# A change to a kernel

A Trainium2 kernel in Tile for eight cores. Each change is traced through the code before it is run; then its result is given, and at the end why.

## The inputs

From the reference program:

~~~python
kernel_name = 'mk_seq_preln_d1_jaxref_r8_61f6dc'
_drawn_inputs = setup_float32
def setup_float32(seed: int=0):
    np.random.seed(seed)
    _w = jnp.asarray
    def _L0_attn_setup():
        import jax, jax.numpy as jnp
        import numpy as np
        N_HEADS = 16
        HEAD_DIM = 64
        ROPE_THETA = 10000.0
        EPS = 1e-06
        def _rmsnorm(x, w):
            rms = jnp.sqrt(jnp.mean(jnp.square(x), axis=-1, keepdims=True) + EPS)
            return x / rms * w
        def _rope(x, cos, sin):
            x1, x2 = jnp.split(x, 2, axis=-1)
            return jnp.concatenate([x1 * cos - x2 * sin, x1 * sin + x2 * cos], axis=-1)
        key = jax.random.key(0)
        ks = jax.random.split(key, 3)
        B, T, C = (2, 256, 128)
        x = jax.random.normal(ks[0], (B, T, C), dtype=jnp.float32)
        wqkv = jax.random.normal(ks[1], (3 * N_HEADS * HEAD_DIM, C), dtype=jnp.float32) * C ** (-0.5)
        wo = jax.random.normal(ks[2], (C, N_HEADS * HEAD_DIM), dtype=jnp.float32) * (N_HEADS * HEAD_DIM) ** (-0.5)
        q_norm_w = jnp.ones((HEAD_DIM,), dtype=jnp.float32)
        k_norm_w = jnp.ones((HEAD_DIM,), dtype=jnp.float32)
        return {'x': x, 'wqkv': wqkv, 'wo': wo, 'q_norm_w': q_norm_w, 'k_norm_w': k_norm_w}
    _L0_attn_in = _L0_attn_setup()
    def _L0_ffn_setup():
        import math
        import jax, jax.numpy as jnp
        import numpy as np
        NUM_EXPERTS = 16
        TOP_K = 2
        CAPACITY_FACTOR = 1.25
        key = jax.random.key(0)
        k1, k2, k3, k4 = jax.random.split(key, 4)
        d, dff, E = (128, 512, NUM_EXPERTS)
        x = jax.random.normal(k1, (4, 256, d), dtype=jnp.float32)
        router_w = jax.random.normal(k2, (E, d), dtype=jnp.float32) * d ** (-0.5)
        router_b = jnp.zeros((E,), dtype=jnp.float32)
        w1 = jax.random.normal(k3, (E, d, dff), dtype=jnp.float32) * 0.02
        b1 = jnp.zeros((E, dff), dtype=jnp.float32)
        w2 = jax.random.normal(k4, (E, dff, d), dtype=jnp.float32) * 0.02
        b2 = jnp.zeros((E, d), dtype=jnp.float32)
        return {'x': x, 'router_w': router_w, 'router_b': router_b, 'w1': w1, 'b1': b1, 'w2': w2, 'b2': b2}
    _L0_ffn_in = _L0_ffn_setup()
    _d = {'L0_attn_x': _L0_attn_in['x'], 'L0_attn_wqkv': _L0_attn_in['wqkv'], 'L0_attn_wo': _L0_attn_in['wo'], 'L0_attn_q_norm_w': _L0_attn_in['q_norm_w'], 'L0_attn_k_norm_w': _L0_attn_in['k_norm_w'], 'L0_ffn_router_w': _L0_ffn_in['router_w'], 'L0_ffn_router_b': _L0_ffn_in['router_b'], 'L0_ffn_w1': _L0_ffn_in['w1'], 'L0_ffn_b1': _L0_ffn_in['b1'], 'L0_ffn_w2': _L0_ffn_in['w2'], 'L0_ffn_b2': _L0_ffn_in['b2']}
    _x0 = _d['L0_attn_x']
    _d['L0_attn_x'] = jax.random.normal(jax.random.fold_in(jax.random.key(0), 1), (8, 512, 128), dtype=_x0.dtype)
    del _x0
    return _d
def setup_float32(seed=0):
    import zlib
    import numpy as np
    out = dict(_drawn_inputs(seed))
    spreads = {'L0_attn_q_norm_w': (1.0, 0.2),
     'L0_attn_k_norm_w': (1.0, 0.2),
     'L0_ffn_router_b': (0.0, 0.294),
     'L0_ffn_b1': (0.0, 0.455),
     'L0_ffn_b2': (0.0, 0.1)}
    factors = {}
    for name, (base, spread) in spreads.items():
        noise = np.random.default_rng([zlib.crc32(name.encode()), seed]).standard_normal(out[name].shape)
        drawn = base * np.exp(spread * noise) if base else spread * noise
        out[name] = jnp.asarray(drawn.astype(out[name].dtype))
    for name, factor in factors.items():
        out[name] = (out[name] * factor).astype(out[name].dtype)
    return out
def setup_inputs():
    return {k: jnp.asarray(v).astype(jnp.bfloat16) for k, v in setup_float32(0).items()}
~~~

## The kernel

This version passes the check below.

~~~python
import numpy as np
import ml_dtypes
import concourse.bass as bass
import concourse.tile as tile
from concourse import mybir
BF = mybir.dt.bfloat16
F32 = mybir.dt.float32
ALU = mybir.AluOpType
ACTF = mybir.ActivationFunctionType
AX = mybir.AxisListType
T, C, H, D, E, F = 512, 128, 16, 64, 16, 512
NT = T // 128
CAP = 640
def input_shard_spec():
    return {"L0_attn_x": (("core_a", "core_b", "hbm"), None, None)}
def _consts():
    p = np.arange(128)
    ident = np.eye(128)
    blk = (p[:, None] // 32 == p[None, :] // 32) / 64.0
    tri = (p[None, :] >= p[:, None]).astype(np.float64)
    su = (p[:, None] < p[None, :]).astype(np.float64)
    ones = np.ones((128, 128))
    ind = (p[:, None] // 32 == np.arange(4)[None, :]) / 64.0
    pad = np.zeros((128, 4))
    inv = 1.0 / 10000.0 ** (np.arange(0, 64, 2, dtype=np.float32) / 64)
    fr = np.arange(T, dtype=np.float32)[None, :] * inv[p % 32][:, None]
    allc = np.concatenate([ident, blk, tri, su, ones, ind, pad, np.cos(fr), np.sin(fr)], 1)
    return allc.astype(ml_dtypes.bfloat16)
def kernel(tc: tile.TileContext, ins: dict, outs: list) -> None:
    nc = tc.nc
    x, wqkv, wo = ins["L0_attn_x"], ins["L0_attn_wqkv"], ins["L0_attn_wo"]
    qw, kw = ins["L0_attn_q_norm_w"], ins["L0_attn_k_norm_w"]
    rw, rb = ins["L0_ffn_router_w"], ins["L0_ffn_router_b"]
    w1, b1, w2, b2 = ins["L0_ffn_w1"], ins["L0_ffn_b1"], ins["L0_ffn_w2"], ins["L0_ffn_b2"]
    out = outs[0]
    cb_d = nc.inline_tensor(_consts(), name="kconst_bf")
    rm_d = nc.inline_tensor(np.tril(np.ones((8, 8), np.float32), -1), name="kconst_rank")
    idf_d = nc.inline_tensor(np.eye(128, dtype=np.float32), name="kconst_idf")
    from contextlib import ExitStack
    ET = mybir.EngineType
    with ExitStack() as st:
        cp = st.enter_context(tc.sbuf_pool(name="const", bufs=1))
        wk = st.enter_context(tc.sbuf_pool(name="work", bufs=2))
        st.enter_context(tc.manual_schedule(engines={ET.PE, ET.Activation, ET.DVE, ET.Pool}))
        ps = ExitStack()
        ps_s = ps.enter_context(tc.psum_pool(name="ps_s", bufs=2))
        ps_o = ps.enter_context(tc.psum_pool(name="ps_o", bufs=1))
        ps_m = ps.enter_context(tc.psum_pool(name="ps_m", bufs=2))
        V, S, P, X = nc.vector, nc.scalar, nc.gpsimd, nc.tensor
        xs = cp.tile([128, NT, C], BF, name="xs")
        nc.sync.dma_start(out=xs[:], in_=x.rearrange("b (p j) c -> p (b j) c", j=NT))
        wrow = cp.tile([4, 32], BF, name="wrow")
        S.dma_start(out=wrow[0:2, :], in_=qw.rearrange("(h i) -> h i", h=2))
        S.dma_start(out=wrow[2:4, :], in_=kw.rearrange("(h i) -> h i", h=2))
        S.preload_act_table_set("natural_log_exp_and_others")
        cb = cp.tile([128, 648], BF, name="cb")
        nc.sync.dma_start(out=cb[:], in_=cb_d[:, 0:648])
        cs = cp.tile([128, 1024], BF, name="cs")
        nc.sync.dma_start(out=cs[:], in_=cb_d[:, 648:648 + 1024])
        wqk = cp.tile([128, 4, 2, 2, C], BF, name="wqk")
        def load_qk(g):
            for n in range(2):
                for h in range(2):
                    src = wqkv[1024 * n + 256 * g:1024 * n + 256 * g + 256, :].rearrange("(j h i) c -> h j i c", j=4, h=2)[h]
                    nc.sync.dma_start(out=wqk[:, g, n, h, :], in_=src)
        load_qk(0)
        wvs = cp.tile([128, 8, C], BF, name="wvs")
        nc.sync.dma_start(out=wvs[:], in_=wqkv[2048:3072, :].rearrange("(n p) c -> p n c", p=128))
        for g in range(1, 4):
            load_qk(g)
        wosb = cp.tile([128, 8, 128], BF, name="wosb")
        nc.sync.dma_start(out=wosb[:], in_=wo.rearrange("c (n e) -> c n e", e=128))
        b1sb = cp.tile([64, 128], BF, name="b1sb")
        nc.sync.dma_start(out=b1sb[:], in_=b1.rearrange("e (k f) -> (e k) f", f=128))
        idf = cp.tile([128, 128], F32, name="idf")
        nc.sync.dma_start(out=idf[:], in_=idf_d[:, :])
        rwsb = cp.tile([16, C], BF, name="rwsb")
        nc.sync.dma_start(out=rwsb[:], in_=rw[:, :])
        rbs = cp.tile([1, E], BF, name="rbs")
        nc.sync.dma_start(out=rbs[:], in_=rb.rearrange("(o e) -> o e", o=1))
        b2sb = cp.tile([16, 128], BF, name="b2sb")
        nc.sync.dma_start(out=b2sb[:], in_=b2[:, :])
        w1sb = cp.tile([128, E, F], BF, name="w1sb")
        w2sb = cp.tile([128, E, 4, C], BF, name="w2sb")
        for q in range(4):
            nc.sync.dma_start(out=w1sb[:, 4 * q:4 * q + 4], in_=w1.rearrange("e d f -> d e f")[:, 4 * q:4 * q + 4])
            nc.sync.dma_start(out=w2sb[:, 4 * q:4 * q + 4], in_=w2.rearrange("e (k p) d -> p e k d", p=128)[:, 4 * q:4 * q + 4])
        ident, blk, tri, su, ones = (cb[:, 128 * i:128 * i + 128] for i in range(5))
        cos, sin = cs[:, 0:512], cs[:, 512:1024]
        va = cp.tile([128, NT, H, 65], BF, name="va")
        P.memset(va[:, :, :, 64:65], 1.0)
        st6 = wk.tile([128, NT, 6], F32, name="l1st")
        mv = wk.tile([128, NT, 2], F32, name="l1mv")
        rs = wk.tile([128, NT], F32, name="l1rs")
        for t in range(NT):
            V.bn_stats(out=st6[:, t, :], in_=xs[:, t, :])
        for t in range(NT):
            V.bn_aggr(out=mv[:, t, :], in_=st6[:, t, :])
        S.activation(out=rs[:], in_=mv[:, :, 1], func=ACTF.Ln, bias=1e-5)
        S.activation(out=rs[:], in_=rs[:], func=ACTF.Exp, scale=-0.5)
        wexp = cp.tile([4, 4, 32], BF, name="wexp")
        V.tensor_copy(wexp[:], wrow[:].unsqueeze(1).broadcast_to([4, 4, 32]))
        wf = cp.tile([128, 4], F32, name="wf")
        pr = ps_m.tile([128, 4], F32, name="m")
        X.matmul(pr[:], wexp[:].rearrange("k j i -> k (j i)"), ident[0:4, 0:4], start=True, stop=True)
        xn = cp.tile([128, NT, C], BF, name="xn")
        for t in range(NT):
            (V if t < 3 else P).tensor_scalar(out=xn[:, t, :], in0=xs[:, t, :], scalar1=mv[:, t, 0:1], scalar2=rs[:, t:t + 1], op0=ALU.subtract, op1=ALU.mult)
        V.tensor_copy(wf[:], pr[:])
        tab = cp.tile([128, 4, 2, 512], BF, name="tab")
        def table(eng, i):
            tr, hf = ((cos, 0), (sin, 1), (sin, 0), (cos, 1))[i]
            for n in range(2):
                eng.tensor_scalar(out=tab[:, i, n, :], in0=tr, scalar1=wf[:, 2 * n + hf:2 * n + hf + 1], scalar2=0.125 if n == 0 else 1.0, op0=ALU.mult, op1=ALU.mult)
        wqT = cp.tile([128, 4, 2, 2, 128], BF, name="wqT")
        def trans_qk(g, evac):
            pw = ps_m.tile([128, 512], BF, name="m")
            for n in range(4):
                X.transpose(pw[:, 128 * n:128 * n + 128], wqk[:, g, n // 2, n % 2, :], ident)
            evac(wqT[:, g].rearrange("c n h m -> c (n h m)"), pw[:])
        xT = cp.tile([128, T], BF, name="xT")
        pt = ps_m.tile([128, 512], BF, name="m")
        for t in range(NT):
            X.transpose(pt[:, 128 * t:128 * t + 128], xn[:, t, :], ident)
        V.tensor_copy(xT[:].rearrange("c (p j) -> c j p", j=NT), pt[:].rearrange("c (j p) -> c j p", j=NT))
        trans_qk(0, S.copy)
        table(P, 1)
        table(V, 0)
        table(V, 2)
        table(V, 3)
        wvT = cp.tile([128, 1024], BF, name="wvT")
        def trans_v(b, evac):
            pw = ps_m.tile([128, 512], BF, name="m")
            for n in range(4):
                X.transpose(pw[:, 128 * n:128 * n + 128], wvs[:, 4 * b + n, :], ident)
            evac(wvT[:, 512 * b:512 * b + 512], pw[:])
        def v_proj(t, b, evac):
            pv = ps_m.tile([128, 512], F32, name="m")
            X.matmul(pv[:], xT[:, 128 * t:128 * t + 128], wvT[:, 512 * b:512 * b + 512], start=True, stop=True)
            evac(va[:, t, 8 * b:8 * b + 8, 0:64], pv[:].rearrange("p (h d) -> p h d", d=64))
        woT = cp.tile([128, 8, 128], BF, name="woT")
        rwT = cp.tile([128, 16], F32, name="rwT")
        b1T = cp.tile([128, 64], F32, name="b1T")
        def trans_wo(b, evac):
            pw = ps_m.tile([128, 512], BF, name="m")
            for n in range(4):
                X.transpose(pw[:, 128 * n:128 * n + 128], wosb[:, 4 * b + n, :], ident)
            evac(woT[:, 4 * b:4 * b + 4].rearrange("c n e -> c (n e)"), pw[:])
        def trans_small():
            pr = ps_m.tile([128, 16], BF, name="m")
            X.transpose(pr[:], rwsb[:], ident[0:16, 0:16])
            V.tensor_copy(rwT[:], pr[:])
            pr = ps_m.tile([128, 64], BF, name="m")
            X.transpose(pr[:], b1sb[:], ident[0:64, 0:64])
            V.tensor_copy(b1T[:], pr[:])
        oT = cp.tile([128, 8, T], BF, name="oT")
        RAa = cp.tile([128, 4, 2, 512], BF, name="RAa")
        RBa = cp.tile([128, 4, 2, 512], BF, name="RBa")
        offs = [0, 512, 896, 1152]
        G = [dict() for _ in range(4)]
        def proj(g, hf, evq, evk):
            d = G[g]
            qkx = d["qk%d" % hf] = wk.tile([128, 2, 512], BF, name="qk%d" % hf)
            for n, ev in enumerate((evq, evk)):
                pq = ps_m.tile([128, 512], F32, name="m")
                X.matmul(pq[:], wqT[:, g, n, hf, :], xT[:], start=True, stop=True)
                ev(qkx[:, n, :], pq[:])
        def square(g, hf):
            d = G[g]
            sq = d["sq%d" % hf] = wk.tile([128, 2, 512], BF, name="sq%d" % hf)
            V.tensor_mul(sq[:], d["qk%d" % hf][:], d["qk%d" % hf][:])
        def rope(g):
            d = G[g]
            A, B = d["qk0"], d["qk1"]
            d["t"] = ta, tb, td, te = [wk.tile([128, 2, 512], BF, name=nm) for nm in ("ta", "tb", "td", "te")]
            P.tensor_mul(tb[:], B[:], tab[:, 1])
            V.tensor_mul(ta[:], A[:], tab[:, 0])
            V.tensor_mul(td[:], A[:], tab[:, 2])
            V.tensor_mul(te[:], B[:], tab[:, 3])
        def ssq(g, n):
            d = G[g]
            d["p%d" % n] = pss = ps_m.tile([128, 512], F32, name="m")
            for hf in range(2):
                X.matmul(pss[:], blk, d["sq%d" % hf][:, n, :], start=hf == 0, stop=hf == 1)
        def ln(g, n):
            d = G[g]
            if n == 0:
                d["ln"] = wk.tile([128, 2, 512], F32, name="ln")
            S.activation(out=d["ln"][:, n, :], in_=d["p%d" % n][:], func=ACTF.Ln, bias=1e-6)
        def rstd(g):
            d = G[g]
            d["rr"] = wk.tile([128, 2, 512], BF, name="rr")
            S.activation(out=d["rr"][:], in_=d["ln"][:], func=ACTF.Exp, scale=-0.5)
        def fin_a(g):
            d = G[g]
            ta, tb, td, te = d["t"]
            V.tensor_add(td[:], td[:], te[:])
        def fin_b(g, eng):
            ta, tb, td, te = G[g]["t"]
            eng.tensor_sub(ta[:], ta[:], tb[:])
        def fin_c(g):
            d = G[g]
            ta, tb, td, te = d["t"]
            V.tensor_mul(RBa[:, g], td[:], d["rr"][:])
            V.tensor_mul(RAa[:, g], ta[:], d["rr"][:])
        def score(g, j, hp):
            d = G[g]
            if j == 0 and hp == 0:
                d["pT"] = wk.tile([128, 4, 1280], BF, name="pT")
            pT = d["pT"]
            w = T - 128 * j
            sp = ps_s.tile([128, 2, 512], F32, name="s")
            for hf, R in enumerate((RBa, RAa)):
                for u in range(2):
                    b = 32 * (2 * hp + u)
                    X.matmul(sp[:, u, 0:w], R[b:b + 32, g, 1, 128 * j:128 * j + 128], R[b:b + 32, g, 0, 128 * j:T], start=hf == 0, stop=hf == 1, tile_position=(b, 0))
            S.activation(out=pT[:, 2 * hp:2 * hp + 2, offs[j]:offs[j] + w], in_=sp[:, :, 0:w], func=ACTF.Exp)
        def sel(g, j):
            v = G[g]["pT"][:, :, offs[j]:offs[j] + 128]
            P.affine_select(out=v, in_=v, pattern=[[0, 4], [1, 128]], compare_op=ALU.is_ge, fill=0.0, base=0, channel_multiplier=-1)
        def pv(g, i):
            d = G[g]
            if i == 0:
                d["ob"] = wk.tile([128, 4, 4, 64], BF, name="ob")
            if i % 2 == 0:
                d["po"] = ps_o.tile([128, 2, 512], F32, name="o")
            pov = d["po"][:, :, 0:260].rearrange("p u (h d) -> p u h d", d=65)
            for h in range(4):
                for j in range(i + 1):
                    o = offs[j] + 128 * (i - j)
                    X.matmul(pov[:, i % 2, h, :], d["pT"][:, h, o:o + 128], va[:, j, 4 * g + h, :], start=j == 0, stop=j == i)
        def norm(g, ip):
            d = G[g]
            pov = d["po"][:, :, 0:260].rearrange("p u (h d) -> p u h d", d=65)
            rd = wk.tile([128, 2, 4], F32, name="rd")
            V.reciprocal(rd[:], pov[:, :, :, 64])
            V.tensor_mul(d["ob"][:, 2 * ip:2 * ip + 2], pov[:, :, :, 0:64], rd[:].unsqueeze(3).broadcast_to([128, 2, 4, 64]))
        def pvt(g, ip, last=False):
            d = G[g]
            pt = ps_m.tile([128, 2, 256], BF, name="m")
            for i in range(2):
                for n in range(2):
                    X.transpose(pt[:, n, 128 * i:128 * i + 128], d["ob"][:, 2 * ip + i, 2 * n:2 * n + 2, :].rearrange("p h d -> p (h d)"), ident)
            V.tensor_copy(oT[:, 2 * g:2 * g + 2, 256 * ip:256 * ip + 256], pt[:])
        vc, sc = V.tensor_copy, S.copy
        d = G[0]
        for hf in range(2):
            d["qk%d" % hf] = wk.tile([128, 2, 512], BF, name="qk%d" % hf)
            d["sq%d" % hf] = wk.tile([128, 2, 512], BF, name="sq%d" % hf)
        pab = [ps_s.tile([128, 2, 512], F32, name="s") for _ in range(2)]
        for hf in range(2):
            for n in range(2):
                X.matmul(pab[hf][:, n, :], wqT[:, 0, n, hf, :], xT[:], start=True, stop=True)
        S.copy(d["qk0"][:], pab[0][:])
        S.activation(out=d["sq1"][:], in_=pab[1][:], func=ACTF.Square)
        V.tensor_copy(d["qk1"][:], pab[1][:])
        S.activation(out=d["sq0"][:], in_=d["qk0"][:], func=ACTF.Square)
        rope(0)
        trans_qk(1, vc)
        ssq(0, 0)
        ssq(0, 1)
        ln(0, 0)
        ln(0, 1)
        rstd(0)
        fin_a(0)
        fin_b(0, V)
        fin_c(0)
        trans_v(0, sc)
        proj(1, 0, sc, sc)
        for g in range(4):
            nx, pvg, pj = g < 3, g > 0, g < 2
            score(g, 0, 0)
            if g == 0:
                proj(1, 1, vc, vc)
                square(1, 0)
                square(1, 1)
            elif nx:
                ssq(g + 1, 0)
                rope(g + 1)
            score(g, 0, 1)
            if nx and g:
                ssq(g + 1, 1)
                ln(g + 1, 0)
                ln(g + 1, 1)
                fin_b(g + 1, P)
            sel(g, 0)
            if g == 0:
                v_proj(0, 0, sc)
                v_proj(1, 0, vc)
            score(g, 1, 0)
            if pvg:
                pv(g - 1, 0)
                pv(g - 1, 1)
                norm(g - 1, 0)
            if g == 0:
                ssq(1, 0)
                ssq(1, 1)
                ln(1, 0)
                ln(1, 1)
                rope(1)
                fin_b(1, P)
            score(g, 1, 1)
            sel(g, 1)
            if nx:
                rstd(g + 1)
                fin_a(g + 1)
            if g == 0:
                trans_qk(2, vc)
                v_proj(2, 0, sc)
                v_proj(3, 0, vc)
            score(g, 2, 0)
            if pvg:
                pv(g - 1, 2)
            if nx:
                fin_c(g + 1)
            score(g, 2, 1)
            sel(g, 2)
            if pvg:
                pv(g - 1, 3)
                norm(g - 1, 1)
                pvt(g - 1, 0)
            if pj:
                proj(g + 2, 0, sc, vc)
                square(g + 2, 0)
            score(g, 3, 0)
            if pj:
                proj(g + 2, 1, sc, vc)
                square(g + 2, 1)
            score(g, 3, 1)
            sel(g, 3)
            if g == 0:
                trans_v(1, sc)
                trans_qk(3, vc)
            if g == 1:
                trans_wo(0, vc)
                trans_wo(1, sc)
                trans_small()
            if g in (0, 1):
                for t in range(2):
                    v_proj(2 * g + t, 1, (sc, vc)[t])
            if pvg:
                pvt(g - 1, 1)
        px = ps_m.tile([128, NT, C], F32, name="m")
        pv(3, 0)
        pv(3, 1)
        norm(3, 0)
        for t in range(NT):
            for n in range(6):
                X.matmul(px[:, t, :], oT[:, n, t:T:NT], woT[:, n, :], start=n == 0 and t == 0, stop=False)
        pv(3, 2)
        pv(3, 3)
        norm(3, 1)
        pvt(3, 0)
        pvt(3, 1)
        x2 = cp.tile([128, NT, C], F32, name="x2")
        xn2 = cp.tile([128, NT, C], F32, name="xn2")
        st6 = wk.tile([128, NT, 6], F32, name="l2st")
        mv = wk.tile([128, NT, 2], F32, name="l2mv")
        rs = wk.tile([128, NT], F32, name="l2rs")
        for t in range(NT):
            for n in range(6, 8):
                X.matmul(px[:, t, :], oT[:, n, t:T:NT], woT[:, n, :], start=False, stop=n == 7 and t == NT - 1)
        for t in range(NT):
            V.tensor_add(x2[:, t, :], px[:, t, :], xs[:, t, :])
            V.bn_stats(out=st6[:, t, :], in_=x2[:, t, :])
            V.bn_aggr(out=mv[:, t, :], in_=st6[:, t, :])
        S.activation(out=rs[:], in_=mv[:, :, 1], func=ACTF.Ln, bias=1e-5)
        S.activation(out=rs[:], in_=rs[:], func=ACTF.Exp, scale=-0.5)
        for t in range(NT):
            (V if t < 3 else P).tensor_scalar(out=xn2[:, t, :], in0=x2[:, t, :], scalar1=mv[:, t, 0:1], scalar2=rs[:, t:t + 1], op0=ALU.subtract, op1=ALU.mult)
        x2Tf = cp.tile([128, T], F32, name="x2Tf")
        x2T = cp.tile([128, T], BF, name="x2T")
        pt = ps_m.tile([128, 512], F32, name="m")
        for t in range(NT):
            X.transpose(pt[:, 128 * t:128 * t + 128], xn2[:, t, :], idf[:])
        S.copy(x2T[:], pt[:])
        V.tensor_copy(x2Tf[:], pt[:])
        ps.close()
        ps_h = st.enter_context(tc.psum_pool(name="ps_h", bufs=4))
        ps_y = st.enter_context(tc.psum_pool(name="ps_y", bufs=2))
        ps_r = st.enter_context(tc.psum_pool(name="ps_r", bufs=2))
        HT = {}
        def up(e, k):
            if k == 0:
                HT[e] = wk.tile([128, 4, T], BF, name="hT")
            ph = ps_h.tile([128, 512], F32, name="h")
            X.matmul(ph[:], w1sb[:, e, 128 * k:128 * k + 128], x2T[:], start=True, stop=True)
            S.activation(out=HT[e][:, k, :], in_=ph[:], func=ACTF.Gelu, bias=b1T[:, 4 * e + k:4 * e + k + 1])
        PY = {}
        def down(e, t):
            if t == 0:
                PY[e] = ps_y.tile([128, NT, C], F32, name="y")
            for k in range(4):
                X.matmul(PY[e][:, t, :], HT[e][:, k, 128 * t:128 * t + 128], w2sb[:, e, k, :], start=k == 0, stop=k == 3)
        def accum(e):
            for t in range(NT):
                V.scalar_tensor_tensor(out=acc[:, t, :], in0=PY[e][:, t, :], scalar=gt[:, t, e:e + 1], in1=acc[:, t, :], op0=ALU.mult, op1=ALU.add)
        pl = ps_r.tile([128, NT, E], F32, name="r")
        for t in range(NT):
            X.matmul(pl[:, t, :], ones[0:1, :], rbs[:], start=True, stop=False)
            X.matmul(pl[:, t, :], x2Tf[:, 128 * t:128 * t + 128], rwT[:], start=False, stop=True)
        lg = cp.tile([128, NT, E], F32, name="lg")
        V.tensor_copy(lg[:], pl[:])
        m8 = cp.tile([128, NT, 8], F32, name="m8")
        for t in range(NT):
            V.max(out=m8[:, t, :], in_=lg[:, t, :])
        mask = cp.tile([128, NT, E], BF, name="mask")
        V.tensor_tensor(out=mask[:], in0=lg[:], in1=m8[:, :, 1:2].broadcast_to([128, NT, E]), op=ALU.is_ge)
        lsh = cp.tile([128, NT, E], F32, name="lsh")
        V.tensor_sub(lsh[:], lg[:], m8[:, :, 0:1].broadcast_to([128, NT, E]))
        pe_ = cp.tile([128, NT, E], F32, name="pe_")
        S.activation(out=pe_[:], in_=lsh[:], func=ACTF.Exp)
        for k in range(4):
            up(0, k)
        pc = ps_r.tile([128, E], F32, name="r")
        for t in range(NT):
            X.matmul(pc[:], ones, mask[:, t, :], start=t == 0, stop=t == NT - 1)
        cnt = cp.tile([128, E], F32, name="cnt")
        V.tensor_copy(cnt[:], pc[:])
        pid = nc.gpsimd.partition_id()
        rmask = cp.tile([128, 8], F32, name="rmask")
        nc.gpsimd.dma_start(out=rmask[:], in_=rm_d[bass.ds(pid, 1), :].broadcast_to([128, 8]))
        call = cp.tile([128, 8, E], F32, name="call")
        with tc.collective(replica_groups=[list(range(8))], shared_outs=[call[:]], sems=1) as cc:
            (recv,) = cc.sems
            inc = cc.remote_dma_broadcast_einops(call[:], cnt[:], remote_sem=recv, repeat="R p f -> S p R f")
            cc.wait_inc(recv, inc, acquire=[call[:]])
        pp = ps_r.tile([128, NT, E], F32, name="r")
        for t in range(NT):
            for u in range(NT):
                X.matmul(pp[:, t, :], su, mask[:, u, :], start=u == 0, stop=t == 0 and u == NT - 1)
            for u in range(t):
                X.matmul(pp[:, t, :], ident, mask[:, u, :], start=False, stop=u == t - 1)
        pos = cp.tile([128, NT, E], F32, name="pos")
        V.tensor_copy(pos[:], pp[:])
        pm = cp.tile([128, NT, E], F32, name="pm")
        V.tensor_mul(pm[:], pe_[:], mask[:])
        den = cp.tile([128, NT], F32, name="den")
        V.reduce_sum(out=den[:], in_=pm[:], axis=AX.X)
        for k in range(4):
            up(1, k)
        for t in range(NT):
            down(0, t)
        cm = cp.tile([128, 8, E], F32, name="cm")
        V.tensor_mul(cm[:], call[:], rmask[:].unsqueeze(2).broadcast_to([128, 8, E]))
        off = cp.tile([128, E], F32, name="off")
        V.reduce_sum(out=off[:], in_=cm[:].rearrange("p r e -> p e r"), axis=AX.X)
        V.tensor_add(pos[:], pos[:], off[:].unsqueeze(1).broadcast_to([128, NT, E]))
        gt = cp.tile([128, NT, E], F32, name="gt")
        V.scalar_tensor_tensor(out=gt[:], in0=pos[:], scalar=float(CAP), in1=pm[:], op0=ALU.is_lt, op1=ALU.mult)
        ks = cp.tile([128, NT], F32, name="ks")
        V.reduce_sum(out=ks[:], in_=gt[:], axis=AX.X)
        V.scalar_tensor_tensor(out=ks[:], in0=den[:], scalar=1e-9, in1=ks[:], op0=ALU.mult, op1=ALU.add)
        V.reciprocal(ks[:], ks[:])
        V.tensor_mul(gt[:], gt[:], ks[:].unsqueeze(2).broadcast_to([128, NT, E]))
        gT = cp.tile([16, T], BF, name="gT")
        pg = ps_r.tile([16, T], F32, name="r")
        for t in range(NT):
            X.transpose(pg[:, 128 * t:128 * t + 128], gt[:, t, :], idf[:])
        V.tensor_copy(gT[:], pg[:])
        acc = cp.tile([128, NT, C], F32, name="acc")
        pb = ps_r.tile([128, NT, C], F32, name="r")
        for t in range(NT):
            X.matmul(pb[:, t, :], gT[:, 128 * t:128 * t + 128], b2sb[:], start=True, stop=True)
        V.tensor_add(acc[:], pb[:], x2[:])
        accum(0)
        for e in range(1, E):
            for t in range(NT):
                if e + 1 < E:
                    up(e + 1, t)
                down(e, t)
            accum(e)
        ob_ = cp.tile([128, NT, C], BF, name="ob_")
        V.tensor_copy(ob_[:], acc[:])
        every = cp.tile([128, 8, NT * C], BF, name="every")
        with tc.collective(replica_groups=[list(range(8))], shared_outs=[every[:]], sems=1) as cc:
            (recv,) = cc.sems
            inc = cc.remote_dma_broadcast_einops(every[:], ob_[:].rearrange("p t c -> p (t c)"), remote_sem=recv, repeat="R p f -> S p R f")
            cc.wait_inc(recv, inc, acquire=[every[:]])
        ov = out.rearrange("b (p j) c -> p b (j c)", j=NT)
        for r in range(2):
            nc.sync.dma_start(out=ov[:, 4 * r:4 * r + 4], in_=every[:, 4 * r:4 * r + 4])
~~~

## The check

Each version is built for the chip and then run in the instruction-level simulator with its race detector on. The run must end, and the outputs must be finite and agree with the reference within bounds. A version can fail by a data race, a semaphore race, a deadlock, NaN or inf, wrong values, a read of memory that it has not written, or a refusal by the build. The simulator fills memory that was never written with NaN and refuses most reads of bytes that still belong to an earlier tile. Tile gives a tile its slot at its first write; tiles of one tag take their slots in the order in which the code first writes them, while other ready work may be reordered; a deadlock over slots is found when the kernel is built. The race detector takes semaphore waits and drains, with what follows from them, as order. Queue order serves between TensorE's matmuls and transposes, except in the row-tile case below; on another engine it does not order a compute instruction's write after an earlier compute instruction's read, whatever the distance. It also counts as data races, when nothing orders them, two engines on one PSUM bank and 32-partition quadrant, reads included; two matmuls from different row tiles of one tiling mode into one bank and quadrant; and two Pool instructions in which different Q7 cores both read or both write the same 16 partitions, the cores being counted from each operand's start partition. A wait on an engine's compute instruction covers its earlier compute instructions. Most reads of SBUF or PSUM bytes last written under another tensor's name are refused, padding included.

## Change 1, to the kernel above

~~~diff
--- before.py
+++ after.py
@@ -47,6 +47,13 @@
         ps_o = ps.enter_context(tc.psum_pool(name="ps_o", bufs=1))
         ps_m = ps.enter_context(tc.psum_pool(name="ps_m", bufs=2))
         V, S, P, X = nc.vector, nc.scalar, nc.gpsimd, nc.tensor
+        zt = cp.tile([128, 512], BF, name="zt")
+        V.memset(zt[:], 0.0)
+        def warm(n):
+            pw = ps_m.tile([128, 512], F32, name="m")
+            for _ in range(n):
+                X.matmul(pw[:], zt[:, 0:128], zt[:], start=True, stop=True)
+        warm(8)
         xs = cp.tile([128, NT, C], BF, name="xs")
         nc.sync.dma_start(out=xs[:], in_=x.rearrange("b (p j) c -> p (b j) c", j=NT))
         wrow = cp.tile([4, 32], BF, name="wrow")
@@ -106,7 +113,7 @@
         xn = cp.tile([128, NT, C], BF, name="xn")
         for t in range(NT):
             (V if t < 3 else P).tensor_scalar(out=xn[:, t, :], in0=xs[:, t, :], scalar1=mv[:, t, 0:1], scalar2=rs[:, t:t + 1], op0=ALU.subtract, op1=ALU.mult)
-        V.tensor_copy(wf[:], pr[:])
+        S.copy(wf[:], pr[:])
         tab = cp.tile([128, 4, 2, 512], BF, name="tab")
         def table(eng, i):
             tr, hf = ((cos, 0), (sin, 1), (sin, 0), (cos, 1))[i]
@@ -246,111 +253,140 @@
         d = G[0]
         for hf in range(2):
             d["qk%d" % hf] = wk.tile([128, 2, 512], BF, name="qk%d" % hf)
-            d["sq%d" % hf] = wk.tile([128, 2, 512], BF, name="sq%d" % hf)
         pab = [ps_s.tile([128, 2, 512], F32, name="s") for _ in range(2)]
         for hf in range(2):
             for n in range(2):
                 X.matmul(pab[hf][:, n, :], wqT[:, 0, n, hf, :], xT[:], start=True, stop=True)
-        S.copy(d["qk0"][:], pab[0][:])
-        S.activation(out=d["sq1"][:], in_=pab[1][:], func=ACTF.Square)
-        V.tensor_copy(d["qk1"][:], pab[1][:])
-        S.activation(out=d["sq0"][:], in_=d["qk0"][:], func=ACTF.Square)
-        rope(0)
-        trans_qk(1, vc)
+                S.copy(d["qk%d" % hf][:, n, :], pab[hf][:, n, :])
+        square(0, 0)
+        d["t"] = ta, tb, td, te = [wk.tile([128, 2, 512], BF, name=nm) for nm in ("ta", "tb", "td", "te")]
+        V.tensor_mul(ta[:], d["qk0"][:], tab[:, 0])
+        P.tensor_mul(tb[:], d["qk1"][:], tab[:, 1])
+        square(0, 1)
+        trans_qk(1, sc)
+        trans_v(0, sc)
         ssq(0, 0)
         ssq(0, 1)
+        V.tensor_mul(td[:], d["qk0"][:], tab[:, 2])
+        V.tensor_mul(te[:], d["qk1"][:], tab[:, 3])
         ln(0, 0)
         ln(0, 1)
         rstd(0)
         fin_a(0)
         fin_b(0, V)
         fin_c(0)
-        trans_v(0, sc)
-        proj(1, 0, sc, sc)
+        def v_pair(t, b, evac):
+            pv = ps_o.tile([128, 2, 512], F32, name="o")
+            for u in range(2):
+                X.matmul(pv[:, u, :], xT[:, 128 * (t + u):128 * (t + u) + 128], wvT[:, 512 * b:512 * b + 512], start=True, stop=True)
+            evac(va[:, t:t + 2, 8 * b:8 * b + 8, 0:64], pv[:].rearrange("p t (h d) -> p t h d", d=64))
+        v_pair(0, 0, sc)
+        proj(1, 0, sc, vc)
+        warm(8)
+        def fill(g, s):
+            n, p, j = g + 1, g - 1, g + 2
+            if g == 0:
+                if s == 0:
+                    proj(1, 1, sc, vc)
+                    square(1, 0)
+                    square(1, 1)
+                elif s == 1:
+                    v_pair(2, 0, vc)
+                    ssq(1, 0)
+                    ssq(1, 1)
+                elif s == 2:
+                    ln(1, 0)
+                    ln(1, 1)
+                    rope(1)
+                    fin_b(1, P)
+                elif s == 3:
+                    sel(0, 0)
+                    trans_qk(2, vc)
+                    fin_a(1)
+                elif s == 4:
+                    rstd(1)
+                    sel(0, 1)
+                elif s == 5:
+                    proj(2, 0, sc, vc)
+                    sel(0, 2)
+                elif s == 6:
+                    proj(2, 1, sc, vc)
+                    fin_c(1)
+                elif s == 7:
+                    sel(0, 3)
+                    trans_qk(3, vc)
+                    square(2, 0)
+                    square(2, 1)
+                return
+            if s == 0:
+                if n < 4:
+                    ssq(n, 0)
+                    ssq(n, 1)
+                    rope(n)
+                    fin_b(n, P)
+                else:
+                    pv(p, 0)
+            elif s == 1:
+                if n < 4:
+                    ln(n, 0)
+                    ln(n, 1)
+                    pv(p, 0)
+                sel(g, 0)
+            elif s == 2:
+                pv(p, 1)
+                norm(p, 0)
+                if n < 4:
+                    fin_a(n)
+                sel(g, 1)
+            elif s == 3:
+                if n < 4:
+                    rstd(n)
+                pv(p, 2)
+            elif s == 4:
+                pv(p, 3)
+                if n < 4:
+                    fin_c(n)
+                norm(p, 1)
+                sel(g, 2)
+                if g == 2:
+                    trans_v(1, vc)
+            elif s == 5:
+                pvt(p, 0)
+                if j < 4:
+                    proj(j, 0, sc, vc)
+                elif g == 2:
+                    v_pair(0, 1, sc)
+            elif s == 6:
+                if j < 4:
+                    square(j, 0)
+                    proj(j, 1, sc, vc)
+                elif g == 2:
+                    v_pair(2, 1, vc)
+                elif g == 3:
+                    trans_wo(0, vc)
+                    pv(3, 0)
+                    pv(3, 1)
+                    norm(3, 0)
+            elif s == 7:
+                sel(g, 3)
+                pvt(p, 1)
+                if j < 4:
+                    square(j, 1)
+                if g == 3:
+                    trans_wo(1, sc)
         for g in range(4):
-            nx, pvg, pj = g < 3, g > 0, g < 2
-            score(g, 0, 0)
-            if g == 0:
-                proj(1, 1, vc, vc)
-                square(1, 0)
-                square(1, 1)
-            elif nx:
-                ssq(g + 1, 0)
-                rope(g + 1)
-            score(g, 0, 1)
-            if nx and g:
-                ssq(g + 1, 1)
-                ln(g + 1, 0)
-                ln(g + 1, 1)
-                fin_b(g + 1, P)
-            sel(g, 0)
-            if g == 0:
-                v_proj(0, 0, sc)
-                v_proj(1, 0, vc)
-            score(g, 1, 0)
-            if pvg:
-                pv(g - 1, 0)
-                pv(g - 1, 1)
-                norm(g - 1, 0)
-            if g == 0:
-                ssq(1, 0)
-                ssq(1, 1)
-                ln(1, 0)
-                ln(1, 1)
-                rope(1)
-                fin_b(1, P)
-            score(g, 1, 1)
-            sel(g, 1)
-            if nx:
-                rstd(g + 1)
-                fin_a(g + 1)
-            if g == 0:
-                trans_qk(2, vc)
-                v_proj(2, 0, sc)
-                v_proj(3, 0, vc)
-            score(g, 2, 0)
-            if pvg:
-                pv(g - 1, 2)
-            if nx:
-                fin_c(g + 1)
-            score(g, 2, 1)
-            sel(g, 2)
-            if pvg:
-                pv(g - 1, 3)
-                norm(g - 1, 1)
-                pvt(g - 1, 0)
-            if pj:
-                proj(g + 2, 0, sc, vc)
-                square(g + 2, 0)
-            score(g, 3, 0)
-            if pj:
-                proj(g + 2, 1, sc, vc)
-                square(g + 2, 1)
-            score(g, 3, 1)
-            sel(g, 3)
-            if g == 0:
-                trans_v(1, sc)
-                trans_qk(3, vc)
-            if g == 1:
-                trans_wo(0, vc)
-                trans_wo(1, sc)
-                trans_small()
-            if g in (0, 1):
-                for t in range(2):
-                    v_proj(2 * g + t, 1, (sc, vc)[t])
-            if pvg:
-                pvt(g - 1, 1)
+            for s in range(8):
+                score(g, s // 2, s % 2)
+                fill(g, s)
         px = ps_m.tile([128, NT, C], F32, name="m")
-        pv(3, 0)
-        pv(3, 1)
-        norm(3, 0)
-        for t in range(NT):
-            for n in range(6):
-                X.matmul(px[:, t, :], oT[:, n, t:T:NT], woT[:, n, :], start=n == 0 and t == 0, stop=False)
         pv(3, 2)
         pv(3, 3)
         norm(3, 1)
         pvt(3, 0)
+        trans_small()
+        for t in range(NT):
+            for n in range(6):
+                X.matmul(px[:, t, :], oT[:, n, t:T:NT], woT[:, n, :], start=n == 0 and t == 0, stop=False)
         pvt(3, 1)
         x2 = cp.tile([128, NT, C], F32, name="x2")
         xn2 = cp.tile([128, NT, C], F32, name="xn2")
@@ -360,18 +396,20 @@
         for t in range(NT):
             for n in range(6, 8):
                 X.matmul(px[:, t, :], oT[:, n, t:T:NT], woT[:, n, :], start=False, stop=n == 7 and t == NT - 1)
-        for t in range(NT):
-            V.tensor_add(x2[:, t, :], px[:, t, :], xs[:, t, :])
+        V.tensor_add(x2[:], px[:], xs[:])
+        for t in range(NT):
             V.bn_stats(out=st6[:, t, :], in_=x2[:, t, :])
+        for t in range(NT):
             V.bn_aggr(out=mv[:, t, :], in_=st6[:, t, :])
         S.activation(out=rs[:], in_=mv[:, :, 1], func=ACTF.Ln, bias=1e-5)
         S.activation(out=rs[:], in_=rs[:], func=ACTF.Exp, scale=-0.5)
-        for t in range(NT):
-            (V if t < 3 else P).tensor_scalar(out=xn2[:, t, :], in0=x2[:, t, :], scalar1=mv[:, t, 0:1], scalar2=rs[:, t:t + 1], op0=ALU.subtract, op1=ALU.mult)
+        S.preload_act_table_set("gelu_and_others")
+        for t in range(NT):
+            (P if t == 0 else V).tensor_scalar(out=xn2[:, t, :], in0=x2[:, t, :], scalar1=mv[:, t, 0:1], scalar2=rs[:, t:t + 1], op0=ALU.subtract, op1=ALU.mult)
         x2Tf = cp.tile([128, T], F32, name="x2Tf")
         x2T = cp.tile([128, T], BF, name="x2T")
         pt = ps_m.tile([128, 512], F32, name="m")
-        for t in range(NT):
+        for t in (1, 2, 3, 0):
             X.transpose(pt[:, 128 * t:128 * t + 128], xn2[:, t, :], idf[:])
         S.copy(x2T[:], pt[:])
         V.tensor_copy(x2Tf[:], pt[:])
@@ -395,6 +433,8 @@
         def accum(e):
             for t in range(NT):
                 V.scalar_tensor_tensor(out=acc[:, t, :], in0=PY[e][:, t, :], scalar=gt[:, t, e:e + 1], in1=acc[:, t, :], op0=ALU.mult, op1=ALU.add)
+        for k in range(4):
+            up(0, k)
         pl = ps_r.tile([128, NT, E], F32, name="r")
         for t in range(NT):
             X.matmul(pl[:, t, :], ones[0:1, :], rbs[:], start=True, stop=False)
@@ -407,11 +447,11 @@
         mask = cp.tile([128, NT, E], BF, name="mask")
         V.tensor_tensor(out=mask[:], in0=lg[:], in1=m8[:, :, 1:2].broadcast_to([128, NT, E]), op=ALU.is_ge)
         lsh = cp.tile([128, NT, E], F32, name="lsh")
-        V.tensor_sub(lsh[:], lg[:], m8[:, :, 0:1].broadcast_to([128, NT, E]))
+        ms = cp.tile([128, NT], F32, name="ms")
+        V.tensor_add(ms[:], m8[:, :, 0], m8[:, :, 1])
+        V.scalar_tensor_tensor(out=lsh[:], in0=ms[:].unsqueeze(2).broadcast_to([128, NT, E]), scalar=-0.5, in1=lg[:], op0=ALU.mult, op1=ALU.add)
         pe_ = cp.tile([128, NT, E], F32, name="pe_")
-        S.activation(out=pe_[:], in_=lsh[:], func=ACTF.Exp)
-        for k in range(4):
-            up(0, k)
+        S.activation(out=pe_[:], in_=lsh[:], func=ACTF.Tanh)
         pc = ps_r.tile([128, E], F32, name="r")
         for t in range(NT):
             X.matmul(pc[:], ones, mask[:, t, :], start=t == 0, stop=t == NT - 1)
@@ -434,7 +474,7 @@
         pos = cp.tile([128, NT, E], F32, name="pos")
         V.tensor_copy(pos[:], pp[:])
         pm = cp.tile([128, NT, E], F32, name="pm")
-        V.tensor_mul(pm[:], pe_[:], mask[:])
+        V.scalar_tensor_tensor(out=pm[:], in0=pe_[:], scalar=1.0, in1=mask[:], op0=ALU.add, op1=ALU.mult)
         den = cp.tile([128, NT], F32, name="den")
         V.reduce_sum(out=den[:], in_=pm[:], axis=AX.X)
         for k in range(4):
~~~

### Trace

**Step 1, the hunks in order.**
- Hunk 1: adds `zt` (bf16, 1 KiB per partition), a V memset, `warm(n)` on tag "m" of `ps_m`, and a call of 8 matmuls.
- Hunk 2: the copy of `wf` from `pr` moves from V to S.
- Hunk 3: the group-0 prologue is rewritten. `sq` is allocated inside `square`, the pab copies run per bank, and `v_pair` on tag "o", a second `warm(8)` and `fill(g, s)` appear. The main loop becomes eight slots, `score(g, s // 2, s % 2)` then `fill(g, s)`. The tail reorders `trans_small`, `px` and `pvt`.
- Hunk 4: one add for `x2`, split stats loops, a gelu table preload, Pool takes t=0 of `xn2`, and the transposes run 1, 2, 3, 0.
- Hunks 5 and 6: `up(0, k)` moves before the router; `lsh` becomes lg minus half of (m1+m2); Exp becomes Tanh.
- Hunk 7: `pm` becomes (pe_ + 1)·mask.

**Step 2, warm.** `V.memset(zt[:], 0.0)` writes all 512 columns before `X.matmul(pw[:], zt[:, 0:128], zt[:], start=True, stop=True)`. The output is one 2 KiB bank. Each matmul starts its own group and nobody reads `pw`; Tile releases it after the last matmul. It closes as finite and bounded.

**Step 3, wf on S.** `pr` is written by the `wexp` matmul, and S reads all 4 columns. `table` on P and V reads `wf` afterwards, and Tile adds those waits. S may read fp32 PSUM. Closed.

**Step 4, prologue.** `pab[hf][:, n, :]` is one bank per n. S copies that bank while PE may write the next bank, so the two never share a bank. `square(0, hf)` allocates `sq0`/`sq1` itself before `ssq(0, n)` reads them. `ta..te` are allocated once and written by V, P, V, V before `fin_a`/`fin_b`. `trans_v(0)` fills wvT columns 0:512 before `v_pair(0, 0, sc)`. That closes the names.

**Step 5, slots of "m" (2) and "o" (1).** Can the two `ssq` tiles starve something? In g=0, `ssq(1,0)` and `ssq(1,1)` come in s=1 and both `ln` calls in s=2, with only a score (`ps_s`) between. For g≥1 they sit in s=0 and s=1, with no "m" tile between. On "o", at g=2: pv(1,0) s1, pv(1,1) and norm s2, pv(1,2) s3, pv(1,3) and norm s4, then `v_pair(0, 1)` s5 and `v_pair(2, 1)` s6. Every tile is evacuated before its successor's first write. In g=3, pv(2,*) ends with norm in s4 and pv(3,0), pv(3,1) and norm follow in s6. No slot cycle is visible.

**Step 6, weights and values.** wqT group 2 is made at g=0 s3 and used at s5; group 3 at g=0 s7, used at g=1 s5. `trans_v(1, vc)` at g=2 s4 precedes `v_pair(0, 1, sc)` at s5; pv(2,*) at g=3 is the first reader of va heads 8–15. woT is finished at g=3 s7, before `px`. All writers precede their readers.

**Step 7, score against sel.** `score(g, j, hp)` writes by `S.activation(out=pT[:, 2 * hp:2 * hp + 2, offs[j]:offs[j] + w], ...)`, so hp=0 writes heads 0–1 and hp=1 writes heads 2–3. `sel(g, j)` reads and rewrites `G[g]["pT"][:, :, offs[j]:offs[j] + 128]`, all four heads. It may therefore come only in fill slot s ≥ 2j+1.
- g=0: sel(0,0) s3, sel(0,1) s4, sel(0,2) s5, sel(0,3) s7. The minima are 1, 3, 5, 7. All hold.
- g≥1: sel(g,0) in s1 holds and sel(g,3) in s7 holds. sel(g,1) is the last line of `elif s == 2`; the minimum is 3. sel(g,2) is in `elif s == 4`; the minimum is 5. Both come one slot early.

**Step 8, does something else write those heads first?** Trip g=1, s=2: `score(1, 1, 0)` has written heads 0–1 at columns 512:896. `fill(1, 2)` then calls `sel(1, 1)`, which reads heads 0–3 at columns 512:640. Heads 2–3 there are written only by `score(1, 1, 1)`, at s=3. Earlier writes of this tile, `score(1, 0, 0)` and `score(1, 0, 1)`, cover columns 0:512 only. Tile derives dependencies from the order of the calls, so nothing makes `sel` wait for a later write; the later write waits for `sel` instead.

The tile is the second slot of tag "pT" (bufs=2) and no earlier pT tile used it. So the Pool instruction reads 2 × 128 elements per partition that were never written, filled with NaN. At g=2 the slot is that of group 0, so the same read meets bytes last written under the earlier tile's name, which is refused. If execution went on, S would overwrite the diagonal block of heads 2–3 unmasked, giving wrong values.

**Step 9, tail.** `px` takes its slot at its first write, after `trans_small`. Its first matmul alone carries start, and oT n 0–5 exist since `pvt(2, 1)` at g=3 s7. The transposes of `pvt(3, 1)` use the other bank. As the Trainium skill's PSUM page has it, only TensorE writes change the bits, and `first_mm` clears only its own bank. The sum stays whole.

**Step 10, router.** With d = l1−l2, 1+tanh(±d/2) is 2σ(±d), whose ratio is e^d. `ks` divides out the common scale, and the 1e-9·den term scales with it. Unselected entries are finite and multiplied by 0. `up(0, k)` uses four "h" slots, and b1T exists by then. The split `x2` add and stats read what V wrote, and the transposes cover all four blocks. Nothing fails here.

**Step 11, weighing.** One fault was found: `sel(g, 1)` and `sel(g, 2)` for g≥1 run before half of their input exists. It is certain on every schedule. It is met at g=1 as a read of unwritten bytes and at g=2 as stale bytes of another tile. NaN detection or unmasked attention would be later faces of it. The forecast is a failure by reading memory that was not written.

Verdict before the run: it reads memory that it has not written, or goes out of bounds (chance of passing: 3 in 100).

### Result

The version read memory that it had not written, or went out of bounds.

~~~text
concourse.bass_interp.WorkerFailure: Worker process crashed during simulation: 1 (exit code 1), 2 (exit code 1), 3 (exit code 1), 4 (exit code 1), 5 (exit code 1), 6 (exit code 1), 7 (exit code 1), 8 (exit code 1)
Worker 1 raised RuntimeError: Attempt to read data for sbuf tensor pT_421 (id: 63) accessed memory that's partially uninitialized
(The other workers' errors are in this exception's `raised`, and on stderr.)
~~~

## Trying a fix

Steps 7 and 8 found it: `pT_421` in the message is the probability tile, "partially uninitialized" because `sel(g, 1)` sits in slot 2 before `score(g, 1, 1)`. Slots 3 and 5 are the earliest legal ones; `sel(g, 2)` has the same slip.

~~~diff
--- before.py
+++ after.py
@@ -338,6 +338,6 @@
                 if n < 4:
                     fin_a(n)
+            elif s == 3:
                 sel(g, 1)
-            elif s == 3:
                 if n < 4:
                     rstd(n)
@@ -348,8 +348,8 @@
                     fin_c(n)
                 norm(p, 1)
-                sel(g, 2)
                 if g == 2:
                     trans_v(1, vc)
             elif s == 5:
+                sel(g, 2)
                 pvt(p, 0)
                 if j < 4:
~~~

Slots 3 and 5 follow both head-pair scores of blocks 1 and 2, so each select reads 4 written heads. The first consumer, `pv(3, 1)` in slot 6 of the last trip, still comes after `sel(3, 1)`; block 2 is read only in the tail. No tile or byte is added, and the slot order of "m" and "o" stays. The remaining risk is a fault in later code that the crash hid. Chance of passing: 90 in 100.

The patched version passed the check.

The run confirms that moving the two calls cures the fault; the patched version was not run on a chip. Neither hunk was tried alone. All eight slots, the warm-up and the new prologue stay; each select is issued one score later. In the forecast, "The first consumer, `pv(3, 1)`" and "block 2 is read only in the tail" hold for group 3 alone: `pv(1, 1)` comes earlier, at g=2, slot 2, and groups 0–2 have block 2 read in the next trip.

## Why change 1 failed

The rule is the check's refusal of reads of memory never written. Tile orders an access only against earlier ones, so the later score waits for `sel`, never the reverse. The loop before the change called each `sel(g, j)` after `score(g, j, 1)`. A chip would be harmed too: by the code, the later Exp overwrites the diagonal block of heads 2–3 without the causal mask (not run).

The trace in hindsight. The forecast was right, and by the real cause: steps 7 and 8 decided it and hold. One statement is false, in step 10: "The split `x2` add and stats read what V wrote". The change merges four adds into the one `V.tensor_add(x2[:], px[:], xs[:])`, which reads `px` from the matmuls and `xs` from a DMA; only the stats read what V wrote. That does not alter the finding. The patched version keeps warm, the prologue, the tags and the tanh gate, so its pass settles those doubts for the simulator only.

To carry over. When work is moved into numbered slots, find for each reader the slot of the last write to any of the bytes it reads, and issue the reader after it; here a mask over four heads needs both head-pair scores issued first.
